# A change to a kernel

A Trainium2 kernel in Tile. Each change is traced through the code before it is run; then its result is given, and at the end why.

## The inputs

From the reference program:

~~~python
kernel_name = 'mk_decoder_postln_d1_seqx_r4_4ad5f7'
~~~

The reference program's inputs, by name, type and shape:

~~~text
x: float32 [16, 256, 256]
ctx_1024: float32 [16, 77, 256]
mask_BxSxS2_if1: int32 [16, 256, 77]
L0_attn_Wq: float32 [256, 1024]
L0_attn_Wk: float32 [256, 1024]
L0_attn_Wv: float32 [256, 1024]
L0_attn_Wo: float32 [1024, 256]
L0_attn_Wa: float32 [256, 16]
L0_attn_ba: float32 [16]
L0_xattn_Wq: float32 [256, 256]
L0_xattn_bq: float32 [256]
L0_xattn_Wk: float32 [256, 256]
L0_xattn_bk: float32 [256]
L0_xattn_Wv: float32 [256, 256]
L0_xattn_bv: float32 [256]
L0_xattn_Wo: float32 [256, 256]
L0_xattn_bo: float32 [256]
L0_ffn_router_w: float32 [8, 256]
L0_ffn_gate_w: float32 [8, 256, 512]
L0_ffn_gate_b: float32 [8, 512]
L0_ffn_up_w: float32 [8, 256, 512]
L0_ffn_up_b: float32 [8, 512]
L0_ffn_down_w: float32 [8, 512, 256]
L0_ffn_down_b: float32 [8, 256]
~~~

## The kernel

This version passes the check below. Parts that the changes do not touch are left out, as marked.

~~~python
import itertools
from contextlib import ExitStack
import concourse.bass as bass
import concourse.tile as tile
from concourse import mybir
from concourse.masks import make_identity
from concourse._compat import with_exitstack
F32 = mybir.dt.float32
F16 = mybir.dt.float16
BF16 = mybir.dt.bfloat16
I32 = mybir.dt.int32
U32 = mybir.dt.uint32
# ... lines 13 to 15 left out
PSUM = bass.MemoryType.PSUM
DRAM = bass.MemoryType.DRAM
P = 128
NB = 16
T = 256
NTOK = NB * T
D = 256
H = 16
DH = 64
NU = 8
TU = 512
NK = 77
E = 8
FF = 512
NPG = NTOK * 2 // 256 + E - 1
# ... lines 31 to 33 left out
SA = 16.0
SO = 32.0
SX = 16.0
SV = 32.0
SG = 16.0
# ... lines 39 to 51 stand in the diff
    make_identity(nc, ident)
    ident16 = const.tile([P, P], F16, name="ident16")
    dve.tensor_copy(ident16, ident)
# ... lines 55 to 58 left out
    xs = dram.tile([NPG * 256, XROW], I32, name="xs")
    wscr = dram.tile([E * P, WROW], I32, name="wscr")
    wscr16 = wscr.bitcast(F16)
    ys = dram.tile([2 * NTOK + P, D], F32, name="ys")
    qd = [dram.tile([2, D, T], F16, name=f"qd{i}") for i in range(NB)]
    kd = [dram.tile([2, D, 2 * NK], F16, name=f"kd{i}") for i in range(NU)]
# ... lines 65 to 71 stand in the diff
        dve.bn_aggr(mv, st)
# ... lines 73 to 78 stand in the diff
    wk = ab.enter_context(tc.tile_pool(name="wk", bufs=2))
    ps = ab.enter_context(tc.tile_pool(name="ps", bufs=1, space=PSUM))
    def split_weight(src, shape, scale, name, chunks, axis=2):
        hi = wA.tile(shape, F16, name=name + "h")
        lo = wA.tile(shape, F16, name=name + "l")
        def piece(c):
            n = shape[2] // chunks
            s = slice(c * n, (c + 1) * n)
            st = wk.tile([P, shape[1], n], F32, name="wst", tag="wst", bufs=2)
# ... lines 88 to 91 left out
    wq = split_weight(a["wq"], [P, 2, H * DH], SA, "wq", 4)
    wkk = split_weight(a["wk"], [P, 2, H * DH], SA, "wk", 4)
    wv = split_weight(a["wv"], [P, 2, H * DH], SA, "wv", 4)
    wo = split_weight(a["wo"], [P, 8, D], SO, "wo", 4)
    cq = split_weight(a["cwq"], [P, 2, D], SX, "cq", 1)
    ck = split_weight(a["cwk"], [P, 2, D], SX, "ck", 1)
    cv = split_weight(a["cwv"], [P, 2, D], SV, "cv", 1)
    co = split_weight(a["cwo"], [P, 2, D], SV, "co", 1)
    rw = split_weight(a["rw"], [P, 2, E], SG, "rw", 1)
    xT = {}
# ... lines 102 to 115 stand in the diff
            for i, j in ((0, 0), (0, 1), (1, 0)):
                pe.matmul(out_, lhsT=lk(l[i], k), rhs=rk(r[j], k),
                          start=start and n == 0, stop=stop and n == 3 * nk - 1)
                n += 1
    wa_f = wA.tile([P, 2, 32], F32, name="wa_f")
    pool.memset(wa_f, 0.0)
    sp.dma_start(wa_f[:, :, 0:H], a["wa"].rearrange("(k p) h -> p k h", p=P))
    bab = wA.tile([P, 1], F32, name="bab")
    pool.memset(bab, 0.0)
    for g in range(4):
        sp.dma_start(bab[32 * g:32 * g + H, :], a["ba"])
    dve.tensor_scalar(bab, bab, 2.0, None, ALU.add)
# ... lines 128 to 304 stand in the diff
    bks = wA.tile([P, 2], F32, name="bks")
    sp.dma_start(bks, a["bk"])
    bv_b = wA.tile([P, D], F32, name="bv_b")
    sp.dma_start(bv_b, a["bv"].broadcast_to([P, D]))
    KX = []
    idk = wA.tile([NK, NK], F16, name="idk")
    dve.tensor_scalar(idk, ident[0:NK, 0:NK], 32768.0, None, ALU.mult)
# ... lines 312 to 381 stand in the diff
            act.copy(q2[:, 0, :], qf)
            pool.tensor_tensor(q2[:, 1, :], qf, q2[:, 0, :], ALU.subtract)
            sp.dma_start(qd[b][:, m * P:m * P + P, :].rearrange("j p n -> p j n"), q2)
            qx = wk.tile([P, 8, T], F16, name="QX", tag="QX", bufs=4)
            for r, j in ((0, 0), (16, 1), (32, 0)):
# ... lines 387 to 393 stand in the diff
        mp = wk.tile([P, 2, 3, H], F16, name="mp", bufs=2)
# ... lines 395 to 413 stand in the diff
        for m in range(2):
            sp.dma_start(QX[m][125:128, :, :], md[b].rearrange("(j h) t -> j h t", j=3)[:, 8 * m:8 * m + 8, :])
        for _ in range(IDLE):
# ... lines 417 to 464 stand in the diff
                       base=-1, channel_multiplier=-1)
    one16 = wA.tile([P, P], F16, name="one16")
    pool.memset(one16, 1.0)
    iota_i = wA.tile([P, NPG], I32, name="iota_i")
    pool.iota(iota_i, pattern=[[1, NPG]], base=0, channel_multiplier=0)
    iota_f = wA.tile([P, NPG], F32, name="iota_f")
# ... lines 471 to 473 left out
    ev = wA.tile([32, P], F16, name="ev")
    ei = wA.tile([32, 1], I32, name="ei")
    pool.iota(ei, pattern=[[0, 1]], base=0, channel_multiplier=1)
    dve.tensor_scalar(ei, ei, 7, None, ALU.bitwise_and)
    dve.tensor_copy(ev, ei.broadcast_to([32, P]))
    cum = wA.tile([P, 5, E], F16, name="cum")
# ... lines 480 to 499 stand in the diff
        for s in range(4):
            dve.max(top[:, s, :], lgs[:, s, :])
            dve.max_index(tix[:, s, :], top[:, s, :], lgs[:, s, :])
        ex = wk.tile([P, 4, E], F32, name="rex", bufs=1)
        dve.tensor_tensor(ex, top, top[:, :, 0:1].broadcast_to([P, 4, E]), ALU.subtract)
        act.activation(ex, ex, AF.Exp)
# ... lines 506 to 516 left out
        m = wk.tile([P, 2, 4, E], F16, name="mk", bufs=1)
        for k in range(2):
            dve.tensor_tensor(m[:, k], iota_f[:, 0:E].unsqueeze(1).broadcast_to([P, 4, E]),
                              tf[:, k].unsqueeze(2).broadcast_to([P, 4, E]), ALU.is_equal)
        ms = wk.tile([P, 4, E], F16, name="msum", bufs=1)
# ... lines 522 to 528 stand in the diff
        pe.matmul(rk[:, 0, :], lhsT=one16, rhs=c0, start=False, stop=True)
# ... lines 530 to 537 stand in the diff
        npf = wk.tile([P, 5, E], F32, name="npf", bufs=1)
        dve.tensor_copy(npf.rearrange("p s e -> p (s e)"), npi)
        new = wk.tile([P, 4, E], F32, name="new", bufs=1)
        dve.tensor_tensor(new, npf[:, 1:5], npf[:, 0:4], ALU.subtract)
        used = wk.tile([P, 1], F32, name="used", bufs=1)
        dve.tensor_reduce(used, npf[:, 0, :], AX.X, ALU.add)
        G = wk.tile([P, 4, E], F32, name="G", bufs=1)
# ... lines 545 to 558 left out
        sl = wk.tile([P, 2, 4 * E], F32, name="sl", bufs=1)
# ... lines 560 to 566 left out
        dve.tensor_reduce(sf, t2.rearrange("p k (s e) -> p k s e", e=E), AX.X, ALU.add)
        si = wk.tile([P, 2, 4], I32, name="si", bufs=2)
        dve.tensor_copy(si, sf)
        dg = wk.tile([32, 32], F32, name="dg", bufs=1)
        dve.tensor_tensor(dg, Gf[0:32, :], ident[0:32, 0:32], ALU.mult)
        gc = wk.tile([32, 1], F32, name="gc", bufs=1)
        dve.tensor_reduce(gc, dg, AX.X, ALU.add)
# ... lines 574 to 581 stand in the diff
        for s in range(4):
            px = rows[s]
            py = wk.tile([P, XROW], I32, name="py", bufs=2)
            dve.tensor_copy(py[:, 0:D].bitcast(F16), px[:, 0:D].bitcast(F16))
            for k, row in ((0, px), (1, py)):
                meta = row[:, D:D + 2]
                dve.tensor_copy(meta[:, 0:1], tok_i[:, k, 4 * u + s:4 * u + s + 1])
# ... lines 589 to 594 stand in the diff
    def clear_slots(i, n):
        r0, r1 = 2 * NPG * i // n, 2 * NPG * (i + 1) // n
        sp.dma_start(xs[r0 * P:r1 * P, :].rearrange("(s p) c -> p s c", p=P),
                     xz.unsqueeze(1).broadcast_to([P, r1 - r0, XROW]))
    def expert(e):
        rows = slice(e * P, e * P + P)
        for off, src in ((0, a["gw"]), (2048, a["uw"]), (4096, a["dw"])):
            v = src[e].rearrange("(k p) f -> p k f", p=P)
            kk = v.shape[1]
            n = kk // 2
            for i in range(2):
                st = wk.tile([P, n, 1024 // kk], F32, name="wst2", tag="wst", bufs=2)
                sp.dma_start(st, v[:, i * n:i * n + n, :])
                w2 = wk.tile([P, 2, 512], F16, name="w2", tag="ex", bufs=3)
                sf = st.rearrange("p k f -> p (k f)")
                act.activation(w2[:, 0, :], sf, AF.Copy, scale=SG)
                dve.scalar_tensor_tensor(w2[:, 1, :], sf, SG, w2[:, 0, :], ALU.mult, ALU.subtract)
                sp.dma_start(wscr16[rows, off:off + 2048].rearrange("p (j f) -> p j f", j=2)[:, :, i * 512:i * 512 + 512], w2)
                yield
    def expert_biases():
        bt = wk.tile([P, E, 8], F32, name="bt", bufs=1)
        sp.dma_start(bt[:, :, 0:4], a["gb"])
        sp.dma_start(bt[:, :, 4:8], a["ub"])
        dve.tensor_scalar(bt[:, :, 4:8], bt[:, :, 4:8], SG, None, ALU.mult)
        sp.dma_start(wscr[:, 3072:3080].bitcast(F32).rearrange("(e p) c -> p e c", p=P), bt)
        pi = wk.tile([2, 1], F32, name="pi", bufs=1)
        pii = wk.tile([2, 1], I32, name="pii", bufs=1)
        pool.iota(pii, pattern=[[0, 1]], base=0, channel_multiplier=1)
        dve.tensor_scalar(pi, pii, -1.0, None, ALU.mult)
        zt = wk.tile([P, D], F16, name="zt", bufs=1)
        pool.memset(zt, 0.0)
        for e in range(E):
            df = wk.tile([2, D], F32, name="df", tag="qf", bufs=2)
            sp.dma_start(df, a["db"][:, e * D:e * D + D].broadcast_to([2, D]))
            dve.tensor_scalar(df, df, SG * SG, None, ALU.mult)
            dh = wk.tile([2, D], F16, name="dh", bufs=1)
            dve.tensor_copy(dh, df)
            dve.scalar_tensor_tensor(dh, dh, pi[:, 0:1], df, ALU.mult, ALU.add)
# ... lines 633 to 714 stand in the diff
    cp = ctx.enter_context(tc.tile_pool(name="cp", bufs=2))
    cs = ctx.enter_context(tc.tile_pool(name="cs", bufs=1, space=PSUM))
    lane = const.tile([P, 1], I32, name="lane")
# ... lines 718 to 720 left out
    wix = const.tile([P, NPG], I32, name="wix")
# ... lines 722 to 724 left out
    def page(g):
        Wi = cp.tile([P, WROW], I32, name="W", bufs=3)
        W = Wi.bitcast(F16)
# ... lines 728 to 736 left out
        xT = cp.tile([P, 2, 2, 256], F16, name="xT", bufs=2)
        for s in range(2):
            tp = cs.tile([P, 2, 2, P], F16, name="tp", tag="t", bufs=2)
# ... lines 740 to 743 left out
        for f in range(4):
            fs = slice(f * P, f * P + P)
# ... lines 746 to 752 left out
        hh = cp.tile([P, 4, 256], F16, name="hh", bufs=2)
# ... lines 754 to 765 left out
    def combine(i):
        y2 = cp.tile([P, 2, D], F32, name="y2", bufs=3)
        for k in range(2):
            sp.dma_start(y2[:, k, :], ys[k * NTOK + i * P:k * NTOK + i * P + P, :])
        x2t = cp.tile([P, D], F32, name="x2c", bufs=3)
        sp.dma_start(x2t, x2d[i * P:i * P + P, :])
# ... lines 772 to 778 stand in the diff
        page(g)
# ... lines 780 to 785 stand in the diff
    import concourse.bacc as bacc
    from concourse.bass_utils import run_bass_kernel_spmd
# ... lines 788 to 790 left out
    ctx_ = n["ctx_1024"].reshape(NB * NK, D)
# ... lines 792 to 809 left out
        feed[f"in_{k}_dram"] = v
        args[k] = nc.dram_tensor(f"in_{k}_dram", v.shape, mybir.dt.from_np(v.dtype), kind="ExternalInput").ap()
# ... lines 812 to 816 stand in the diff
~~~

## The check

Each version is built for the chip and then run in the instruction-level simulator with its race detector on. The run must end, and the outputs must be finite and agree with the reference within bounds. A version can fail by a data race, a semaphore race, a deadlock, NaN or inf, wrong values, a read of memory that it has not written, or a refusal by the build. The simulator fills memory that was never written with NaN and refuses most reads of bytes that still belong to an earlier tile. Tile gives a tile its slot at its first write; tiles of one tag take their slots in the order in which the code first writes them, while other ready work may be reordered; a deadlock over slots is found when the kernel is built. The race detector takes semaphore waits and drains, with what follows from them, as order. Queue order serves between TensorE's matmuls and transposes, except in the row-tile case below; on another engine it does not order a compute instruction's write after an earlier compute instruction's read, whatever the distance. It also counts as data races, when nothing orders them, two engines on one PSUM bank and 32-partition quadrant, reads included; two matmuls from different row tiles of one tiling mode into one bank and quadrant; and two Pool instructions in which different Q7 cores both read or both write the same 16 partitions, the cores being counted from each operand's start partition. A wait on an engine's compute instruction covers its earlier compute instructions. Most reads of SBUF or PSUM bytes last written under another tensor's name are refused, padding included.

## Change 1, to the kernel above

~~~diff
--- before.py
+++ after.py
@@ -39,13 +39,15 @@
 SP_ = 1.0 / 64.0
 UPTO = "C"
 IDLE = 3
-LAG = 8
-DCA = 2
+LAG = 0
 DCB = 5
+HEADS = [(2 * u + b, 2 * j + eo) for u in range(NU) for j in range(8) for b in range(2) for eo in range(2)]
+PIN = ("PE",)
 @with_exitstack
 def decoder(ctx: ExitStack, tc: tile.TileContext, a, out):
     nc = tc.nc
     act, dve, pool, pe, sp = nc.scalar, nc.vector, nc.gpsimd, nc.tensor, nc.sync
+    PLE = pool
     const = ctx.enter_context(tc.tile_pool(name="const", bufs=1))
     dram = ctx.enter_context(tc.tile_pool(name="dram", bufs=1, space=DRAM))
     ident = const.tile([P, P], F32, name="ident")
@@ -65,7 +67,7 @@
     md = [dram.tile([48, T], F16, name=f"md{i}") for i in range(NB)]
     pe_tab = const.tile([P, NPG], F32, name="pe_tab")
     pool.memset(pe_tab, 0.0)
-    def layernorm(src, dst, wp, tag):
+    def layernorm(src, dst, wp):
         st = wp.tile([P, 6], F32, name="bst", bufs=4)
         dve.bn_stats(st, src)
         mv = wp.tile([P, 2], F32, name="bmv", bufs=4)
@@ -73,6 +75,7 @@
         r = wp.tile([P, 1], F32, name="brs", bufs=4)
         dve.tensor_scalar(r, mv[:, 1:2], LN_EPS, None, ALU.add)
         pool.tensor_tensor(r, r, mhalf, ALU.pow)
+        yield
         dve.tensor_scalar(dst, src, mv[:, 0:1], r[:, 0:1], ALU.subtract, ALU.mult)
     ab = ExitStack()
     wA = ab.enter_context(tc.tile_pool(name="wA", bufs=1))
@@ -102,14 +105,18 @@
     def prep_x(u):
         xh = wk.tile([P, 2, TU], F16, name="xh", bufs=2)
         xl = wk.tile([P, 2, TU], F16, name="xl", bufs=2)
+        xT[u] = (xh, xl)
+        xf = []
         for b in range(2):
             t0 = u * TU + b * T
+            xf.append(wk.tile([P, 2, T], F32, name="xf", tag="wst", bufs=2))
+            sp.dma_start(xf[b], a["xT"][:, t0:t0 + T].rearrange("(k p) t -> p k t", p=P))
+        yield
+        for b in range(2):
             s = slice(b * T, b * T + T)
-            xf = wk.tile([P, 2, T], F32, name="xf", tag="wst", bufs=2)
-            sp.dma_start(xf, a["xT"][:, t0:t0 + T].rearrange("(k p) t -> p k t", p=P))
-            act.copy(xh[:, :, s], xf)
-            pool.tensor_tensor(xl[:, :, s], xf, xh[:, :, s], ALU.subtract)
-        xT[u] = (xh, xl)
+            act.copy(xh[:, :, s], xf[b])
+            pool.tensor_tensor(xl[:, :, s], xf[b], xh[:, :, s], ALU.subtract)
+            yield
     def mm3(out_, l, r, lk, rk, nk, start=True, stop=True):
         n = 0
         for k in range(nk):
@@ -128,177 +135,165 @@
     ones_t = wA.tile([P, 1], F32, name="ones_t")
     pool.memset(ones_t, 1.0)
     def decay(g):
-        z = ps.tile([P, T], F32, name="z", tag="m", bufs=2)
+        z = ps.tile([P, T], F32, name="z", tag="m", bufs=3)
         for i in range(4):
             b = 4 * g + i
             xd = wk.tile([P, 2, T], F32, name="xd", tag="wst", bufs=2)
             sp.dma_start(xd, a["xT"][:, b * T:(b + 1) * T].rearrange("(k p) t -> p k t", p=P))
             for k in range(2):
                 pe.matmul(z[32 * i:32 * i + 32, :], lhsT=wa_f[:, k, :], rhs=xd[:, k, :], start=k == 0, stop=k == 1)
+            yield
         zb = wk.tile([P, T], F32, name="zb", tag="ex", bufs=3)
         dve.tensor_scalar(zb, z, bab[:, 0:1], None, ALU.add)
         na = wk.tile([P, T], F32, name="na", tag="ex", bufs=3)
         dve.scalar_tensor_tensor(na, zb, -1.0, zb, ALU.mult, ALU.min)
         act.activation(na, na, AF.Exp)
         act.activation(na, na, AF.Ln, bias=1.0)
+        yield
         dve.scalar_tensor_tensor(zb, zb, 0.0, na, ALU.min, ALU.subtract)
         L = na
         dve.tensor_tensor_scan(L, ones_t.broadcast_to([P, T]), zb, 0.0, ALU.mult, ALU.add)
         sp.dma_start(lp[4 * g:4 * g + 4].rearrange("b h t -> (b h) t"), L)
-        lt = ps.tile([P, 2, P], F32, name="lt", tag="m", bufs=2)
+        yield
+        lt = ps.tile([P, 2, P], F32, name="lt", tag="m", bufs=3)
         for c in range(2):
             pe.transpose(lt[:, c, :], L[:, c * P:c * P + P], ident)
+        yield
         dve.tensor_scalar(LT[g], lt, -1.0, None, ALU.mult)
+        yield
     LT = [wA.tile([P, 2, P], F32, name=f"LT{g}") for g in range(4)]
     Lb = {}
     def load_decay(b, q):
         t = wk.tile([P, 4, T], F32, name="Lb", bufs=3)
         sp.dma_start(t, lp[b:b + 1, 4 * q:4 * q + 4, :].broadcast_to([P, 4, T]))
         Lb[b, q] = t
-    decays = []
-    def decay_head(b, h):
+    Dcs = {}
+    def decay_head(m):
+        b, h = HEADS[m]
+        if m % 32 % 8 in (0, 2):
+            load_decay(b, h // 4)
         Dc = wk.tile([P, 3, P], F32, name="Dc", bufs=DCB)
         lb, bias = Lb[b, h // 4], LT[b // 4][:, :, 32 * (b % 4) + h]
         act.activation(Dc[:, 0:2, :], lb[:, h % 4, :].rearrange("p (a t) -> p a t", a=2), AF.Exp, bias=bias[:, 0:1])
         act.activation(Dc[:, 2, :], lb[:, h % 4, P:T], AF.Exp, bias=bias[:, 1:2])
         pool.affine_select(out=Dc[:, 0:3:2, :], in_=Dc[:, 0:3:2, :], pattern=[[0, 2], [1, P]],
                            compare_op=ALU.is_ge, fill=0.0, base=0, channel_multiplier=-1)
-        return Dc
-    order = [(2 * u + b, 2 * j + eo) for u in range(NU) for j in range(8) for b in range(2) for eo in range(2)]
-    Dcs = {}
-    ahead = iter(order)
-    def next_decay():
-        k = next(ahead, None)
-        if k:
-            b, h = k
-            if h % 4 == 0:
-                load_decay(b, h // 4)
-            Dcs[k] = decay_head(b, h)
+        Dcs[m] = Dc
     x1 = {}
     bo_b = wA.tile([P, D], F32, name="bo_b")
     sp.dma_start(bo_b, a["bo"].broadcast_to([P, D]))
-    def attn(u):
+    QK, VV, Ss, Ws, Os, oT = {}, {}, {}, {}, {}, {}
+    def project_v(g, b):
+        u = g // 4
         xh, xl = xT[u]
-        oT = {}
-        def vproj(g):
-            Vh = wk.tile([P, 2, 2, 4, DH + 1], F16, name="Vh", bufs=2)
-            Vl = wk.tile([P, 2, 2, 4, DH + 1], F16, name="Vl", bufs=2)
-            pool.memset(Vh.rearrange("p b t h d -> p (b t h) d")[:, :, DH:DH + 1], 1.0)
-            pool.memset(Vl.rearrange("p b t h d -> p (b t h) d")[:, :, DH:DH + 1], 0.0)
-            fs = slice(g * 256, g * 256 + 256)
-            for b in range(2):
-                pv = ps.tile([P, 2, 256], F32, name="pv", tag="pj", bufs=3)
-                for tb in range(2):
-                    tk = slice(b * T + tb * P, b * T + tb * P + P)
-                    mm3(pv[:, tb, :], (xh, xl), wv, lambda x, k: x[:, k, tk], lambda w, k: w[:, k, fs], 2)
-                pv3 = pv.rearrange("p t (h d) -> p (t h) d", d=DH)
-                vh = Vh[:, b].rearrange("p t h d -> p (t h) d")[:, :, 0:DH]
-                vl = Vl[:, b].rearrange("p t h d -> p (t h) d")[:, :, 0:DH]
-                act.activation(vh, pv3, AF.Copy, scale=1.0 / SA)
-                dve.scalar_tensor_tensor(vl, pv3, 1.0 / SA, vh, ALU.mult, ALU.subtract)
-            return Vh, Vl
-        def qk(j):
-            fs = slice(j * P, (j + 1) * P)
-            parts = []
-            for w in (wq, wkk):
-                pj = ps.tile([P, TU], F32, name="pj", tag="pj", bufs=3)
-                mm3(pj, w, (xh, xl), lambda w_, k: w_[:, k, fs], lambda x, k: x[:, k, :], 2)
-                ex = wk.tile([P, TU], F32, name="ex", tag="ex", bufs=3)
-                act.activation(ex, pj, AF.Exp, scale=1.0 / SA)
-                dve.tensor_scalar(ex, ex, 1.0, SA, ALU.min, ALU.mult)
-                dve.scalar_tensor_tensor(ex, pj, 0.0, ex, ALU.max, ALU.add)
-                hh = wk.tile([P, TU], F16, name="hh", tag="hh", bufs=2)
-                ll = wk.tile([P, TU], F16, name="ll", tag="ll", bufs=4)
-                act.copy(hh, ex)
-                pool.tensor_tensor(ll, ex, hh, ALU.subtract)
-                parts.append((hh, ll))
-            (qh, ql), (kh, kl) = parts
-            KP = wk.tile([P, 2, TU], F16, name="KP", bufs=3)
-            QP = wk.tile([P, 2, TU], F16, name="QP", bufs=3)
-            lo_, up_ = slice(0, 64), slice(64, 128)
-            sp.dma_start(KP[lo_, 0, :], kh[lo_])
-            sp.dma_start(KP[up_, 0, :], kl[lo_])
-            sp.dma_start(QP[lo_, 0, :], qh[lo_])
-            sp.dma_start(QP[up_, 0, :], qh[lo_])
-            sp.dma_start(KP[up_, 1, :], kh[up_])
-            sp.dma_start(KP[lo_, 1, :], kl[up_])
-            sp.dma_start(QP[lo_, 1, :], qh[up_])
-            sp.dma_start(QP[up_, 1, :], qh[up_])
-            return KP, QP, ql
-        def head(b, g, pr, eo, KP, QP, ql, O, Vh, Vl):
-            h = 4 * g + 2 * pr + eo
-            rows = slice(64 * eo, 64 * eo + 64)
-            t0 = b * T
-            next_decay()
-            Dc = Dcs.pop((2 * u + b, h))
-            S = ps.tile([P, 384], F32, name="S", tag="sl", bufs=2)
-            for c, n, s0, q0 in ((0, 256, t0, t0), (256, 128, t0 + P, t0 + P)):
-                pe.matmul(S[:, c:c + n], lhsT=KP[:, eo, s0:s0 + P], rhs=QP[:, eo, q0:q0 + n],
-                          start=True, stop=False)
-                pe.matmul(S[:, c:c + n], lhsT=KP[rows, eo, s0:s0 + P], rhs=ql[rows, q0:q0 + n],
-                          start=False, stop=True)
-            W = Dc.rearrange("p a t -> p (a t)")
-            dve.scalar_tensor_tensor(W, S, SP_ / (SA * SA), W, ALU.mult, ALU.mult)
-            Wh = wk.tile([P, 384], F16, name="Wh", bufs=3)
-            Wl = wk.tile([P, 384], F16, name="Wl", bufs=3)
-            act.copy(Wh, W)
-            pool.tensor_tensor(Wl, W, Wh, ALU.subtract)
-            for tb in range(2):
-                o = O[:, tb, eo, :]
-                srcs = [(0, 0)] if tb == 0 else [(128, 0), (256, 1)]
-                mm = []
-                for c, sb in srcs:
-                    mm += [(Wh, Vh, c, sb), (Wh, Vl, c, sb), (Wl, Vh, c, sb)]
-                for i, (w_, v_, c, sb) in enumerate(mm):
-                    pe.matmul(o, lhsT=w_[:, c:c + P], rhs=v_[:, b, sb, h - 4 * g, :], start=i == 0, stop=i == len(mm) - 1)
-        def norm(b, g, pr, O):
-            rd = wk.tile([P, 2, 2], F32, name="rd", bufs=4)
-            dve.tensor_scalar(rd, O[:, :, :, DH], 1e-6 * SP_, None, ALU.add)
-            dve.reciprocal(rd, rd)
-            on = wk.tile([P, 2, 2, DH], F32, name="on", tag="on", bufs=3)
-            dve.tensor_tensor(on, O[:, :, :, 0:DH], rd.unsqueeze(3).broadcast_to([P, 2, 2, DH]), ALU.mult)
-            j = 2 * g + pr
-            tp = ps.tile([P, 2, P], F32, name="tp", tag="lo", bufs=1)
-            for tb in range(2):
-                pe.transpose(tp[:, tb, :], on[:, tb].rearrange("p h d -> p (h d)"), ident)
-            oh, ol = oT[b, j // 4]
-            act.copy(oh[:, :, j % 4, :], tp)
-            dve.tensor_tensor(ol[:, :, j % 4, :], tp, oh[:, :, j % 4, :], ALU.subtract)
-        ready = {}
-        def project(j):
-            ready[j] = qk(j)
-            if j % 2 == 0:
-                ready["v", j // 2] = vproj(j // 2)
-        def heads(j):
-            if j % 4 == 0:
-                for b in range(2):
-                    oT[b, j // 4] = [wk.tile([P, 2, 4, P], F16, name=n, tag=n, bufs=3) for n in ("oh", "ol")]
-            KP, QP, ql = ready.pop(j)
-            Vh, Vl = ready["v", j // 2]
-            for b in range(2):
-                O = ps.tile([P, 2, 2, DH + 1], F32, name="O", tag="lo", bufs=1)
-                for eo in range(2):
-                    head(b, j // 2, j % 2, eo, KP, QP, ql, O, Vh, Vl)
-                    yield
-                norm(b, j // 2, j % 2, O)
-                yield
-        def post(b, hf):
-            if hf == 0:
-                t0 = u * TU + b * T
-                x1b = wk.tile([P, 2, D], F32, name="x1b", bufs=4)
-                sp.dma_start(x1b, a["x"][t0:t0 + T, :].rearrange("(s p) d -> p s d", p=P))
-                x1[2 * u + b] = x1b
-            x1b = x1[2 * u + b]
-            y = ps.tile([P, 2, D], F32, name="y", tag="m", bufs=2)
-            for tb in range(2):
-                mm3(y[:, tb, :], oT[b, hf], wo, lambda o_, k: o_[:, tb, k, :], lambda w, k: w[:, 4 * hf + k, :], 4)
-                yield
-            dve.scalar_tensor_tensor(x1b, y, 1.0 / SO, x1b, ALU.mult, ALU.add)
-            if hf == 1:
-                for tb in range(2):
-                    layernorm(x1b[:, tb, :], x1b[:, tb, :], wk, "a")
-            yield
-        return project, heads, post
+        fs = slice(g % 4 * 256, g % 4 * 256 + 256)
+        pv = ps.tile([P, 2, 256], F32, name="pv", tag="pj", bufs=2)
+        for tb in range(2):
+            tk = slice(b * T + tb * P, b * T + tb * P + P)
+            mm3(pv[:, tb, :], (xh, xl), wv, lambda x, k: x[:, k, tk], lambda w, k: w[:, k, fs], 2)
+        yield
+        Vh = wk.tile([P, 2, 4, DH + 1], F16, name="Vh", bufs=4)
+        Vl = wk.tile([P, 2, 4, DH + 1], F16, name="Vl", bufs=4)
+        pool.memset(Vh.rearrange("p t h d -> p (t h) d")[:, :, DH:DH + 1], 1.0)
+        pool.memset(Vl.rearrange("p t h d -> p (t h) d")[:, :, DH:DH + 1], 0.0)
+        pv3 = pv.rearrange("p t (h d) -> p (t h) d", d=DH)
+        vh = Vh.rearrange("p t h d -> p (t h) d")[:, :, 0:DH]
+        vl = Vl.rearrange("p t h d -> p (t h) d")[:, :, 0:DH]
+        act.activation(vh, pv3, AF.Copy, scale=1.0 / SA)
+        dve.scalar_tensor_tensor(vl, pv3, 1.0 / SA, vh, ALU.mult, ALU.subtract)
+        VV[g, b] = (Vh, Vl)
+    def project(p, w, name):
+        u, j = p // 8, p % 8
+        fs = slice(j * P, (j + 1) * P)
+        pj = ps.tile([P, TU], F32, name="pj", tag="pj", bufs=2)
+        mm3(pj, w, xT[u], lambda w_, k: w_[:, k, fs], lambda x, k: x[:, k, :], 2)
+        yield
+        ex = wk.tile([P, TU], F32, name="ex", tag="ex", bufs=3)
+        act.activation(ex, pj, AF.Exp, scale=1.0 / SA)
+        dve.tensor_scalar(ex, ex, 1.0, SA, ALU.min, ALU.mult)
+        dve.scalar_tensor_tensor(ex, pj, 0.0, ex, ALU.max, ALU.add)
+        yield
+        hh = wk.tile([P, TU], F16, name="hh", tag="hh", bufs=2)
+        ll = wk.tile([P, TU], F16, name=name + "l", bufs=2 if name == "k" else 4)
+        act.copy(hh, ex)
+        pool.tensor_tensor(ll, ex, hh, ALU.subtract)
+        yield
+        lo_, up_ = slice(0, 64), slice(64, 128)
+        X = wk.tile([P, 2, TU], F16, name=name + "P", bufs=3)
+        sp.dma_start(X[lo_, 0, :], hh[lo_])
+        sp.dma_start(X[up_, 1, :], hh[up_])
+        x2_ = ll if name == "k" else hh
+        sp.dma_start(X[up_, 0, :], x2_[lo_])
+        sp.dma_start(X[lo_, 1, :], x2_[up_])
+        QK[p, name] = (X, ll)
+    def scores(m):
+        p, b, eo = m // 4, m // 2 % 2, m % 2
+        rows = slice(64 * eo, 64 * eo + 64)
+        (KP, _), (QP, ql) = QK[p, "k"], QK[p, "q"]
+        t0 = b * T
+        S = ps.tile([P, 384], F32, name="S", tag="sl", bufs=2)
+        for c, n, s0, q0 in ((0, 256, t0, t0), (256, 128, t0 + P, t0 + P)):
+            pe.matmul(S[:, c:c + n], lhsT=KP[:, eo, s0:s0 + P], rhs=QP[:, eo, q0:q0 + n],
+                      start=True, stop=False)
+            pe.matmul(S[:, c:c + n], lhsT=KP[rows, eo, s0:s0 + P], rhs=ql[rows, q0:q0 + n],
+                      start=False, stop=True)
+        Ss[m] = S
+    def weigh(m):
+        W = Dcs[m].rearrange("p a t -> p (a t)")
+        dve.scalar_tensor_tensor(W, Ss.pop(m), SP_ / (SA * SA), W, ALU.mult, ALU.mult)
+    def split(m):
+        W = Dcs.pop(m).rearrange("p a t -> p (a t)")
+        Wh = wk.tile([P, 384], F16, name="Wh", bufs=2)
+        Wl = wk.tile([P, 384], F16, name="Wl", bufs=2)
+        act.copy(Wh, W)
+        pool.tensor_tensor(Wl, W, Wh, ALU.subtract)
+        Ws[m] = (Wh, Wl)
+    def values(m):
+        p, b, eo = m // 4, m // 2 % 2, m % 2
+        if eo == 0:
+            Os[m // 2] = ps.tile([P, 2, 2, DH + 1], F32, name="O", tag="lo", bufs=1)
+        O = Os[m // 2]
+        Wh, Wl = Ws.pop(m)
+        Vh, Vl = VV[m // 8, b]
+        hq = m // 4 % 2 * 2 + eo
+        for tb in range(2):
+            mm = []
+            for c, sb in [(0, 0)] if tb == 0 else [(128, 0), (256, 1)]:
+                mm += [(Wh, Vh, c, sb), (Wh, Vl, c, sb), (Wl, Vh, c, sb)]
+            for i, (w_, v_, c, sb) in enumerate(mm):
+                pe.matmul(O[:, tb, eo, :], lhsT=w_[:, c:c + P], rhs=v_[:, sb, hq, :],
+                          start=i == 0, stop=i == len(mm) - 1)
+    def normalise(n):
+        p, b = n // 2, n % 2
+        j, u = p % 8, p // 8
+        O = Os.pop(n)
+        yield
+        rd = wk.tile([P, 2, 2], F32, name="rd", bufs=4)
+        dve.tensor_scalar(rd, O[:, :, :, DH], 1e-6 * SP_, None, ALU.add)
+        dve.reciprocal(rd, rd)
+        on = wk.tile([P, 2, 2, DH], F32, name="on", tag="on", bufs=2)
+        dve.tensor_tensor(on, O[:, :, :, 0:DH], rd.unsqueeze(3).broadcast_to([P, 2, 2, DH]), ALU.mult)
+        yield
+        tp = ps.tile([P, 2, P], F32, name="tp", tag="m", bufs=3)
+        for tb in range(2):
+            pe.transpose(tp[:, tb, :], on[:, tb].rearrange("p h d -> p (h d)"), ident)
+        yield
+        if j % 4 == 0:
+            oT[2 * u + b, j // 4] = [wk.tile([P, 2, 4, P], F16, name=n_, tag=n_, bufs=3) for n_ in ("oh", "ol")]
+        oh, ol = oT[2 * u + b, j // 4]
+        act.copy(oh[:, :, j % 4, :], tp)
+        dve.tensor_tensor(ol[:, :, j % 4, :], tp, oh[:, :, j % 4, :], ALU.subtract)
+    def post(bb, hf, tb):
+        if hf == 0 and tb == 0:
+            x1[bb] = wk.tile([P, 2, D], F32, name="x1b", bufs=4)
+            sp.dma_start(x1[bb], a["x"][bb * T:bb * T + T, :].rearrange("(s p) d -> p s d", p=P))
+        x1b = x1[bb][:, tb, :]
+        y = ps.tile([P, D], F32, name="y", tag="m", bufs=3)
+        mm3(y, oT[bb, hf], wo, lambda o_, k: o_[:, tb, k, :], lambda w, k: w[:, 4 * hf + k, :], 4)
+        yield
+        dve.scalar_tensor_tensor(x1b, y, 1.0 / SO, x1b, ALU.mult, ALU.add)
+        if hf == 1:
+            yield from layernorm(x1b, x1b, wk)
     bqs = wA.tile([P, 2], F32, name="bqs")
     sp.dma_start(bqs, a["bq"])
     dve.tensor_scalar(bqs, bqs, 0.25, None, ALU.mult)
@@ -312,70 +307,76 @@
     crow = wA.tile([1, 2, NK], F16, name="crow")
     pool.memset(crow[:, 0, :], 32768.0)
     pool.memset(crow[:, 1, :], 1.0)
-    for i in range(1):
-        t = wA.tile([P, 2, H, NK], F16, name=f"KX{i}")
-        t3 = t.rearrange("p b h n -> p (b h) n")
-        sp.dma_start(t3[48:48 + NK], idk.unsqueeze(1).broadcast_to([NK, 2 * H, NK]))
+    for i in range(2):
+        t = wA.tile([P, H, NK], F16, name=f"KX{i}")
+        sp.dma_start(t[48:48 + NK], idk.unsqueeze(1).broadcast_to([NK, H, NK]))
         for r, c in ((125, 0), (126, 1), (127, 1)):
-            sp.dma_start(t3[r:r + 1], crow[:, c:c + 1, :].broadcast_to([1, 2 * H, NK]))
+            sp.dma_start(t[r:r + 1], crow[:, c:c + 1, :].broadcast_to([1, H, NK]))
         KX.append(t)
     VX = {}
     def prep_ctx(u):
         n0 = 2 * u * NK
         cf = wk.tile([P, 2, 2 * NK], F32, name="cf", tag="wst", bufs=2)
         sp.dma_start(cf, a["ctxT"][:, n0:n0 + 2 * NK].rearrange("(k p) n -> p k n", p=P))
+        yield
         ch = wk.tile([P, 2, 2 * NK], F16, name="ch", bufs=1)
         cl = wk.tile([P, 2, 2 * NK], F16, name="cl", bufs=1)
         act.copy(ch, cf)
         dve.tensor_tensor(cl, cf, ch, ALU.subtract)
+        yield
         for m in range(2):
-            kp = ps.tile([P, 2 * NK], F32, name="kp", tag="m", bufs=2)
+            kp = ps.tile([P, 2 * NK], F32, name="kp", tag="m", bufs=3)
             mm3(kp, (ck[0], ck[1]), (ch, cl), lambda w, k: w[:, k, m * P:m * P + P], lambda x, k: x[:, k, :], 2)
-            kf = wk.tile([P, 2 * NK], F32, name="kf", tag="on", bufs=3)
+            yield
+            kf = wk.tile([P, 2 * NK], F32, name="kf", tag="on", bufs=2)
             dve.tensor_scalar(kf, kp, 1.0 / SX, bks[:, m:m + 1], ALU.mult, ALU.add)
             k2 = wk.tile([P, 2, 2 * NK], F16, name="k2", tag="q2", bufs=2)
             dve.tensor_copy(k2[:, 0, :], kf)
             dve.tensor_tensor(k2[:, 1, :], kf, k2[:, 0, :], ALU.subtract)
             sp.dma_start(kd[u][:, m * P:m * P + P, :].rearrange("j p n -> p j n"), k2)
-        kx = KX[0].rearrange("p b h n -> p h b n")
         for b in range(2):
-            for r, j in ((0, 0), (16, 0), (32, 1)):
-                sp.dma_start(KX[0][r:r + 16, b, :, :],
-                             kd[u][j, :, b * NK:b * NK + NK].rearrange("(h r) n -> r h n", r=16))
-        for b in range(2):
-            vp = ps.tile([NK, D], F32, name="vp", tag="m", bufs=2)
+            vp = ps.tile([NK, D], F32, name="vp", tag="m", bufs=3)
             mm3(vp, (ch, cl), cv, lambda x, k: x[:, k, b * NK:b * NK + NK], lambda w, k: w[:, k, :], 2)
-            vf = wk.tile([NK, D], F32, name="vf", tag="on", bufs=3)
+            yield
+            vf = wk.tile([NK, D], F32, name="vf", tag="on", bufs=2)
             dve.scalar_tensor_tensor(vf, vp, 1.0 / SV, bv_b[0:NK], ALU.mult, ALU.add)
-            vx = wk.tile([NK, 2, H, 17], F16, name="vx", bufs=3)
+            vx = wk.tile([NK, 2, H, 17], F16, name="vx", bufs=4)
             pool.memset(vx[:, 0, :, 16:17], 1.0)
             pool.memset(vx[:, 1, :, 16:17], 0.0)
             vf3 = vf.rearrange("p (h d) -> p h d", d=16)
             dve.tensor_copy(vx[:, 0, :, 0:16], vf3)
             dve.tensor_tensor(vx[:, 1, :, 0:16], vf3, vx[:, 0, :, 0:16], ALU.subtract)
             VX[2 * u + b] = vx
+        yield
     def xattn(b, x2):
+        u = b // 2
+        for r, j in ((0, 0), (16, 0), (32, 1)):
+            sp.dma_start(KX[b % 2][r:r + 16, :, :],
+                         kd[u][j, :, b % 2 * NK:b % 2 * NK + NK].rearrange("(h r) n -> r h n", r=16))
         x1b, vx = x1[b], VX[b]
-        kx = KX[0]
+        kx = KX[b % 2]
         x1h = wk.tile([P, 2, T], F16, name="x1h", bufs=2)
         x1l = wk.tile([P, 2, T], F16, name="x1l", bufs=2)
+        mi = wk.tile([NK, T], I32, name="mi", tag="qf", bufs=2)
+        sp.dma_start(mi, a["maskT"][b])
+        tps = []
         for tb in range(2):
-            tp = ps.tile([P, 2, P], F32, name="tp", tag="m", bufs=2)
+            tp = ps.tile([P, 2, P], F32, name="tp", tag="m", bufs=3)
             for k in range(2):
                 pe.transpose(tp[:, k, :], x1b[:, tb, k * P:k * P + P], ident)
+            yield
             s = slice(tb * P, tb * P + P)
             act.copy(x1h[:, :, s], tp)
             dve.tensor_tensor(x1l[:, :, s], tp, x1h[:, :, s], ALU.subtract)
             pool.tensor_tensor(x1b[:, tb, :], x1b[:, tb, :], bo_b, ALU.add)
-            yield
-        mi = wk.tile([NK, T], I32, name="mi", tag="qf", bufs=2)
-        sp.dma_start(mi, a["maskT"][b])
         mb = wk.tile([NK, T], F16, name="mb", bufs=2)
         dve.tensor_scalar(mb, mi, 0.0, -32768.0, ALU.is_equal, ALU.mult)
+        yield
         QX = []
         for m in range(2):
-            qp = ps.tile([P, T], F32, name="qp", tag="m", bufs=2)
+            qp = ps.tile([P, T], F32, name="qp", tag="m", bufs=3)
             mm3(qp, cq[0:2], (x1h, x1l), lambda w, k: w[:, k, m * P:m * P + P], lambda x, k: x[:, k, :], 2)
+            yield
             qf = wk.tile([P, T], F32, name="qf", tag="qf", bufs=2)
             dve.tensor_scalar(qf, qp, 0.25 / SX, bqs[:, m:m + 1], ALU.mult, ALU.add)
             q2 = wk.tile([P, 2, T], F16, name="q2", tag="q2", bufs=2)
@@ -387,7 +388,6 @@
                 sp.dma_start(qx[r:r + 16, :, :], qd[b][j, m * P:m * P + P].rearrange("(h r) t -> r h t", r=16))
             sp.dma_start(qx[48:48 + NK, :, :], mb.unsqueeze(1).broadcast_to([NK, 8, T]))
             QX.append(qx)
-            yield
         for _ in range(IDLE):
             yield
         mx = wk.tile([P, 2, H], F32, name="mx", bufs=2)
@@ -395,19 +395,21 @@
         for tb in range(2):
             s = slice(tb * P, tb * P + P)
             for h0, n in ((0, 6), (6, 6), (12, 4)):
-                sc = ps.tile([P, 6, NK], F32, name="sc", tag="m", bufs=2)
+                sc = ps.tile([P, 6, NK], F32, name="sc", tag="m", bufs=3)
                 for i in range(n):
-                    pe.matmul(sc[:, i, :], lhsT=QX[(h0 + i) // 8][0:125, (h0 + i) % 8, s], rhs=kx[0:125, b % 2, h0 + i, :], start=True, stop=True)
+                    pe.matmul(sc[:, i, :], lhsT=QX[(h0 + i) // 8][0:125, (h0 + i) % 8, s], rhs=kx[0:125, h0 + i, :], start=True, stop=True)
+                yield
                 dve.tensor_reduce(mx[:, tb, h0:h0 + n], sc[:, 0:n, :], AX.X, ALU.max)
-                yield
         r1 = wk.tile([P, 2, H], F32, name="mr", bufs=2)
         dve.tensor_scalar(mp[:, :, 0, :], mx, -1.0 / 32768.0, None, ALU.mult)
         dve.scalar_tensor_tensor(r1, mp[:, :, 0, :], -32768.0, mx, ALU.mult, ALU.subtract)
         dve.tensor_copy(mp[:, :, 1, :], r1)
         dve.tensor_tensor(mp[:, :, 2, :], r1, mp[:, :, 1, :], ALU.subtract)
-        tm = ps.tile([48, 2, P], F16, name="tm", tag="m", bufs=2)
+        yield
+        tm = ps.tile([48, 2, P], F16, name="tm", tag="m", bufs=3)
         for tb in range(2):
             pe.transpose(tm[:, tb, :], mp[:, tb].rearrange("p j h -> p (j h)"), ident16)
+        yield
         ms = wk.tile([48, T], F16, name="ms", bufs=2)
         dve.tensor_copy(ms, tm.rearrange("p a t -> p (a t)"))
         sp.dma_start(md[b], ms)
@@ -417,48 +419,61 @@
             yield
         ch = wk.tile([P, 2, 2, P], F16, name="oxh", bufs=2)
         cl = wk.tile([P, 2, 2, P], F16, name="oxl", bufs=2)
-        for m in range(2):
-            pp = []
-            for hp in range(4 * m, 4 * m + 4):
-                st = ps.tile([NK, 2, T], F32, name="st", tag="m", bufs=2)
-                for i in range(2):
-                    pe.matmul(st[:, i, :], lhsT=kx[:, b % 2, 2 * hp + i, :], rhs=QX[m][:, (2 * hp + i) % 8, :], start=True, stop=True)
-                pt = wk.tile([NK, 2, T], F32, name="pt", tag="ex", bufs=3)
-                ph = wk.tile([NK, 2, T], F16, name="ph", bufs=5)
-                pl = wk.tile([NK, 2, T], F16, name="pl", bufs=5)
-                act.activation(pt, st, AF.Exp)
-                act.activation(ph, st, AF.Exp)
-                dve.tensor_tensor(pl, pt, ph, ALU.subtract)
-                pp.append((ph, pl))
-                yield
-            O2 = ps.tile([P, 2, 8, 17], F32, name="O2", tag="m", bufs=2)
+        pp = []
+        def finish(m):
+            O2 = ps.tile([P, 2, 8, 17], F32, name="O2", tag="m", bufs=3)
             for tb in range(2):
                 s = slice(tb * P, tb * P + P)
                 for h in range(8):
-                    ph, pl = pp[h // 2]
+                    ph, pl = pp[4 * m + h // 2]
                     for n, (w_, j) in enumerate(((ph, 0), (ph, 1), (pl, 0))):
                         pe.matmul(O2[:, tb, h, :], lhsT=w_[:, h % 2, s], rhs=vx[:, j, 8 * m + h, :], start=n == 0, stop=n == 2)
+            yield
             rd = wk.tile([P, 2, 8], F32, name="rd2", bufs=2)
             dve.reciprocal(rd, O2[:, :, :, 16])
-            on = wk.tile([P, 2, 8, 16], F32, name="on2", tag="on", bufs=3)
+            on = wk.tile([P, 2, 8, 16], F32, name="on2", tag="on", bufs=2)
             dve.tensor_tensor(on, O2[:, :, :, 0:16], rd.unsqueeze(3).broadcast_to([P, 2, 8, 16]), ALU.mult)
-            tp = ps.tile([P, 2, P], F32, name="tp", tag="m", bufs=2)
+            yield
+            tp = ps.tile([P, 2, P], F32, name="tp", tag="m", bufs=3)
             for tb in range(2):
                 pe.transpose(tp[:, tb, :], on[:, tb].rearrange("p h d -> p (h d)"), ident)
+            yield
             act.copy(ch[:, m], tp)
             dve.tensor_tensor(cl[:, m], tp, ch[:, m], ALU.subtract)
-            yield
+        side = None
+        for hp in range(8):
+            st = ps.tile([NK, 2, T], F32, name="st", tag="m", bufs=3)
+            for i in range(2):
+                pe.matmul(st[:, i, :], lhsT=kx[:, 2 * hp + i, :], rhs=QX[hp // 4][:, (2 * hp + i) % 8, :], start=True, stop=True)
+            if side:
+                next(side, None)
+            yield
+            pt = wk.tile([NK, 2, T], F32, name="pt", tag="ex", bufs=3)
+            ph = wk.tile([NK, 2, T], F16, name="ph", bufs=5)
+            pl = wk.tile([NK, 2, T], F16, name="pl", bufs=5)
+            act.activation(pt, st, AF.Exp)
+            act.activation(ph, st, AF.Exp)
+            PLE.tensor_tensor(pl, pt, ph, ALU.subtract)
+            pp.append((ph, pl))
+            if hp == 3:
+                side = finish(0)
+        for _ in side:
+            yield
+        yield
+        for _ in finish(1):
+            yield
+        yield
         for tb in range(2):
-            y = ps.tile([P, D], F32, name="y", tag="m", bufs=2)
+            y = ps.tile([P, D], F32, name="y", tag="m", bufs=3)
             mm3(y, (ch, cl), co, lambda o_, k: o_[:, k, tb, :], lambda w, k: w[:, k, :], 2)
+            yield
             pre = x1b[:, tb, :]
             dve.scalar_tensor_tensor(pre, y, 1.0 / SV, x1b[:, tb, :], ALU.mult, ALU.add)
             x2t = wk.tile([P, D], F32, name="x2t", bufs=2)
-            layernorm(pre, x2t, wk, "b")
+            yield from layernorm(pre, x2t, wk)
             t0 = b * T + tb * P
             sp.dma_start((out if UPTO == "B" else x2d)[t0:t0 + P, :], x2t)
             x2.append(x2t)
-            yield
     tri = wA.tile([P, P], F16, name="tri")
     pool.memset(tri, 1.0)
     pool.affine_select(out=tri, in_=tri, pattern=[[1, P]], compare_op=ALU.is_ge, fill=0.0,
@@ -480,20 +495,25 @@
     pool.memset(cum, 0.0)
     cur = wA.tile([P, 5, E], F32, name="cur")
     pool.memset(cur, 0.0)
-    def token_rows(b, tb, x2t):
+    def token_rows(b, tb, x2t, lgs):
         s = 2 * (b % 2) + tb
         pxi = wk.tile([P, XROW], I32, name="px", tag="px", bufs=5)
         px = pxi.bitcast(F16)
         act.copy(px[:, 0:D], x2t)
         dve.tensor_tensor(px[:, D:2 * D], x2t, px[:, 0:D], ALU.subtract)
-        tp = ps.tile([P, 4, P], F16, name="tx", tag="m", bufs=2)
+        rows[b // 2].append(pxi)
+        yield
+        tp = ps.tile([P, 4, P], F16, name="tx", tag="m", bufs=3)
         for c in range(4):
             pe.transpose(tp[:, c, :], px[:, c * P:c * P + P], ident16)
+        yield
         xt = wk.tile([P, 4, P], F16, name="xt", bufs=2)
         act.copy(xt, tp)
-        lg = ps.tile([P, E], F32, name="lg", tag="m", bufs=2)
+        yield
+        lg = ps.tile([P, E], F32, name="lg", tag="m", bufs=3)
         mm3(lg, (0, 2), rw[0:2], lambda o_, k: xt[:, o_ + k, :], lambda w, k: w[:, k, :], 2)
-        return pxi, lg
+        yield
+        dve.tensor_scalar(lgs[:, s, :], lg, 1.0 / SG, None, ALU.mult)
     def route(u, rows, lgs):
         top = wk.tile([P, 4, 8], F32, name="top", bufs=1)
         tix = wk.tile([P, 4, 8], U32, name="tix", bufs=1)
@@ -522,7 +542,8 @@
         dve.tensor_tensor(ms, m[:, 0], m[:, 1], ALU.add)
         for s in range(4):
             dve.tensor_tensor(cum[:, s + 1, :], cum[:, s, :], ms[:, s, :], ALU.add)
-        rk = ps.tile([P, 2, 4 * E], F32, name="rk", tag="m", bufs=2)
+        yield
+        rk = ps.tile([P, 2, 4 * E], F32, name="rk", tag="m", bufs=3)
         c0 = cum[:, 0:4, :].rearrange("p s e -> p (s e)")
         m0, m1 = m[:, 0].rearrange("p s e -> p (s e)"), m[:, 1].rearrange("p s e -> p (s e)")
         pe.matmul(rk[:, 0, :], lhsT=tri, rhs=m0, start=True, stop=False)
@@ -530,8 +551,9 @@
         pe.matmul(rk[:, 1, :], lhsT=tri, rhs=m1, start=True, stop=False)
         pe.matmul(rk[:, 1, :], lhsT=one16, rhs=c0, start=False, stop=False)
         pe.matmul(rk[:, 1, :], lhsT=one16, rhs=m0, start=False, stop=True)
-        cb = ps.tile([P, 5 * E], F32, name="cb", tag="m", bufs=2)
+        cb = ps.tile([P, 5 * E], F32, name="cb", tag="m", bufs=3)
         pe.matmul(cb, lhsT=one16, rhs=cum.rearrange("p s e -> p (s e)"), start=True, stop=True)
+        yield
         npi = wk.tile([P, 5 * E], I32, name="npi", bufs=1)
         dve.tensor_scalar(npi, cb, 255.0, None, ALU.add)
         dve.tensor_scalar(npi, npi, 8, None, ALU.logical_shift_right)
@@ -574,8 +596,10 @@
         dve.tensor_scalar(gc, gc, -1.0, None, ALU.add)
         oh_ = wk.tile([32, NPG], F16, name="oneh", bufs=1)
         dve.tensor_scalar(oh_, iota_f[0:32, :], gc[:, 0:1], None, ALU.is_equal)
-        pp = ps.tile([P, NPG], F32, name="pp", tag="m", bufs=2)
+        yield
+        pp = ps.tile([P, NPG], F32, name="pp", tag="m", bufs=3)
         pe.matmul(pp, lhsT=ev, rhs=oh_, start=True, stop=True)
+        yield
         dve.tensor_tensor(pe_tab, pe_tab, pp, ALU.add)
         dve.tensor_copy(cum[:, 0, :], cum[:, 4, :])
         dve.tensor_copy(cur[:, 0, :], cur[:, 4, :])
@@ -589,6 +613,7 @@
                 dve.tensor_copy(meta.bitcast(F32)[:, 1:2], wt[:, k, s:s + 1])
                 pool.indirect_dma_start(out=xs[:], out_offset=bass.IndirectOffsetOnAxis(ap=si[:, k, s:s + 1], axis=0),
                                         in_=row, in_offset=None)
+                yield
     xz = wk.tile([P, XROW], I32, name="xz", tag="px", bufs=5)
     pool.memset(xz, 0)
     pool.iota(xz[:, D:D + 1], pattern=[[0, 1]], base=2 * NTOK, channel_multiplier=1)
@@ -633,82 +658,104 @@
             sp.dma_start(wscr16[e * P:e * P + 2, 6160:6416], dh)
             sp.dma_start(wscr16[e * P + 2:e * P + P, 6160:6416], zt[2:P, :])
     rows, lgs = {}, {}
-    def behind(u, b, post):
-        for _ in range(LAG * b):
-            yield
-        yield from post(b, 1)
-        bb = 2 * u + b
-        if UPTO == "A":
-            sp.dma_start(out[bb * T:(bb + 1) * T, :].rearrange("(s p) d -> p s d", p=P), x1[bb])
-            return
+    def behind(bb):
+        u, b = bb // 2, bb % 2
         x2 = []
         yield from xattn(bb, x2)
-        if UPTO == "C":
-            if b == 0:
-                rows[u], lgs[u] = [], wk.tile([P, 4, E], F32, name="lgs", bufs=2)
-            for tb in range(2):
-                px, lg = token_rows(bb, tb, x2[tb])
-                dve.tensor_scalar(lgs[u][:, 2 * b + tb, :], lg, 1.0 / SG, None, ALU.mult)
-                rows[u].append(px)
+        if UPTO != "C":
+            return
+        if b == 0:
+            rows[u], lgs[u] = [], wk.tile([P, 4, E], F32, name="lgs", bufs=2)
+        for tb in range(2):
+            yield from token_rows(bb, tb, x2[tb], lgs[u])
+        if b == 1:
+            yield
+            yield from route(u, rows.pop(u), lgs.pop(u))
+    def chain(*steps):
+        for f in steps:
+            yield from f()
+    def load_weights(ws, c):
+        def f():
+            for w in ws:
+                w[2](c)
                 yield
-        if b == 1:
-            if u + 1 < NU:
-                prep_ctx(u + 1)
-            yield
-            if UPTO == "C":
-                route(u, rows.pop(u), lgs.pop(u))
+        return f
+    live, streams = [], []
+    def advance(l):
+        for g in list(l):
+            if next(g, 0) == 0:
+                l.remove(g)
+    def start(g, l):
+        if next(g, 0) != 0:
+            l.append(g)
+    agenda = {}
+    def at(n, f, l=None):
+        agenda.setdefault(n, []).append((f, l))
+    for p in range(8 * NU):
+        at(4 * p - 10, lambda p=p: project(p, wq, "q"), live)
+        at(4 * p - 8, lambda p=p: project(p, wkk, "k"), live)
+    for g in range(4 * NU):
+        at(8 * g - 5, lambda g=g: project_v(g, 0), live)
+        at(8 * g - 1, lambda g=g: project_v(g, 1), live)
+    for u in range(NU):
+        n = 32 * u + 17
+        for hf in range(2):
+            for b in range(2):
+                for tb in range(2):
+                    at(n, lambda x=(2 * u + b, hf, tb): post(*x), live)
+                    n += 4 if u < NU - 1 or hf == 0 else 1
+            for b in range(2):
+                if hf == 1:
+                    at(32 * u + (40 if u < NU - 1 else 37) + 8 * b + LAG * b, lambda bb=2 * u + b: behind(bb), streams)
+        if u:
+            at(32 * u - 20, lambda u=u: prep_x(u), streams)
+        at(32 * u + 24, lambda u=u: prep_ctx(u), streams)
+    for g in range(1, 4):
+        at(32 * (2 * g - 1) - 2, lambda g=g: decay(g), streams)
+    for c in range(1, 4):
+        at(8 * c - 18, lambda c=c: chain(load_weights((wq, wkk, wv), c)), streams)
+    for c in range(4):
+        at(2 * c + 8, lambda c=c: chain(load_weights((wo,), c)), streams)
+    for i, w in enumerate((ck, cv, cq, co, rw)):
+        at(20 + i, lambda w=w: chain(load_weights((w,), 0)), streams)
+    if UPTO == "C":
+        for i in range(4):
+            at(40 + 8 * i, lambda i=i: chain(lambda: iter([clear_slots(i, 4)])), streams)
+        at(60, lambda: iter([expert_biases()]), streams)
     def weights():
         for e in range(E):
-            yield from expert(e)
-    prep_x(0)
+            for _ in expert(e):
+                for _ in range(3):
+                    yield
+    at(64, weights, streams)
+    w0 = [prep_x(0), decay(0)]
+    next(w0[0])
     wq[2](0)
     wkk[2](0)
+    for g in w0:
+        for _ in g:
+            pass
     wv[2](0)
-    decay(0)
-    for c in range(1, 4):
-        wq[2](c)
-        wkk[2](c)
-        wv[2](c)
-    for c in range(4):
-        wo[2](c)
-    for w in (cq, ck, cv, co, rw):
-        w[2](0)
-    prep_ctx(0)
-    for i in range(4):
-        clear_slots(i, 4)
-    expert_biases()
-    units = {0: attn(0)}
-    units[0][0](0)
-    streams = []
-    for _ in range(DCA):
-        next_decay()
-    def advance():
-        for st in list(streams):
-            if next(st, 0) == 0:
-                streams.remove(st)
-    wts = weights()
-    for i in range(8 * NU):
-        u, j = i // 8, i % 8
-        if j == 4 and u + 1 < NU:
-            prep_x(u + 1)
-            if u % 2 == 1:
-                decay((u + 1) // 2)
-        if j == 7 and u + 1 < NU:
-            units[u + 1] = attn(u + 1)
-        if i + 1 < 8 * NU:
-            units[(i + 1) // 8][0]((i + 1) % 8)
-        for n, _ in enumerate(units[u][1](j)):
-            advance()
-            if n == 0:
-                next(wts, None)
-        if j == 3:
-            streams.append(itertools.chain(units[u][2](0, 0), units[u][2](1, 0)))
-        if j == 7:
-            streams += [behind(u, b, units[u][2]) for b in range(2)]
-    while streams:
-        advance()
-    for _ in wts:
-        pass
+    NS = 32 * NU
+    n = -10
+    while n < NS + 8 or live or streams:
+        if 0 <= n + 2 < NS:
+            scores(n + 2)
+        if 0 <= n + 1 < NS:
+            split(n + 1)
+        advance(live)
+        if 0 <= n + 2 < NS:
+            weigh(n + 2)
+        advance(streams)
+        for f, l in agenda.pop(n, []):
+            start(f(), l)
+        if 0 <= n + 3 < NS:
+            decay_head(n + 3)
+        if 0 <= n < NS:
+            values(n)
+            if n % 2 == 1:
+                start(normalise(n // 2), live)
+        n += 1
     ab.close()
     if UPTO != "C":
         return
@@ -772,7 +819,8 @@
         o = cp.tile([P, D], F32, name="oc", bufs=3)
         dve.tensor_tensor(o, y2[:, 0, :], y2[:, 1, :], ALU.add)
         dve.tensor_tensor(o, o, x2t, ALU.add)
-        layernorm(o, o, cp, "c")
+        for _ in layernorm(o, o, cp):
+            pass
         sp.dma_start(out[i * P:i * P + P, :], o)
     done = 0
     for g in range(NPG):
@@ -780,6 +828,14 @@
         while done < NTOK // P and min(done + E - 1, NPG - 1) <= g:
             combine(done)
             done += 1
+def in_order(nc, tc):
+    last = {}
+    order = mybir.DependencyInfo(mybir.DependencyClass.NoSync, mybir.DependencyReason.DATA)
+    for i in list(nc.cur_bb.bb.instructions):
+        if i.engine in [getattr(mybir.EngineType, e) for e in PIN]:
+            if i.engine in last:
+                tc.add_manual_dep(i, last[i.engine], order, reason="order")
+            last[i.engine] = i.name
 _OUT = ("out_0_dram", (NB, T, D))
 def kernel(**inputs):
     import numpy as np
@@ -812,5 +868,6 @@
     o = nc.dram_tensor(_OUT[0], (NTOK, D), F32, kind="ExternalOutput").ap()
     with tile.TileContext(nc) as tc:
         decoder(tc, args, o)
+        in_order(nc, tc)
     r = run_bass_kernel_spmd(nc, [feed], core_ids=[0])
     return r.results[0][_OUT[0]].reshape(NB, T, D)
~~~

### Trace

1. The diff, hunk by hunk.
- Constants: LAG 0, DCA removed, HEADS and PIN added; PLE = pool.
- layernorm becomes a generator with one yield. prep_x holds both `xf` tiles (tag wst, bufs 2) across a yield.
- decay: yields, tag m bufs 3. decay_head takes m, loads `Lb`, fills `Dcs`.
- attn is replaced by project_v, project, scores, weigh, split, values, normalise, post. Tags: pj 2, sl 2, lo 1, m 3, on 2, Wh/Wl 2, kl 2, ql 4, Vh/Vl 4.
- KX becomes two `[P, H, NK]` tiles; prep_ctx and xattn yield; vx bufs 4; `pl` moves to Pool; `finish` is interleaved.
- token_rows and route become generators. The driver becomes an agenda over n. in_order adds NoSync edges between PE instructions.

2. PSUM: before, m 2 + pj 3 + sl 2 + lo 1 = 8 banks; after, 3 + 2 + 2 + 1 = 8. The largest tiles are `pv`, `pj` and `st` at 512 fp32, one bank each. This fits.

3. SBUF: with slots padded to 32 bytes, Vh/Vl go from 8320 bytes to 8448 (1056 * 4 * 2). KX is unchanged at 4928. Wh/Wl lose 1536 and on loses 1024; kl plus ql replace ll at +2048; vx adds 1088. The net is about +704 bytes; whether it fits depends on what the version before left free, which is not summed here.

4. Are Q and K ready before scores? For pair p, q starts at n = 4p-10 and its X is written at 4p-7; k is written at 4p-5. scores(4p) runs at n = 4p-2. For p=0 these are -7, -5 and -2. The last read is at 4p+1. Slot reuse for kP (3) comes at 4p+7, and for ql (4) at 4p+8. Closed.

5. Weights: `wq[2](0)`, wkk and wv chunk 0 precede the loop. Chunk c starts at 8c-18: c=1 at -10, -9, -8; first use is project p=2 at -2 and project_v(1) at 3. c=3 runs at 6, 7, 8; uses are at 14 and 19. wo finishes at 14, before post at 17. ck lands at 20, rw at 24; prep_ctx(0) uses ck at 26. No unwritten read.

6. V: project_v(g,0) finishes at 8g-4, (g,1) at 8g. values(8g) runs after advance in that step, and b=1 is needed at 8g+2. Four slots cover it.

7. Decay: `Dc` for m is made at n=m-3, weighed at m-2, split at m-1; three live of five. `m % 32 % 8 in (0, 2)` is exactly where b=0 and b=1 get a new q. decay(1) starts at 30 and writes LT at 37; decay_head(64) needs it at 61. decay(0) is drained before the loop.

8. O has one slot. values(1) completes it at n=1; normalise pops it, and at n=2 the live advance issues its reads, before values(2) writes the next O. The tp transposes run at 3, the oT copy at 4. The same order holds at n=255..258.

9. oT, three slots: (0,0) and (1,0) are written from n=4 and 6, (0,1) at 20, (1,1) at 22. Could (1,1) need a slot read only later? Its slot is (0,0), last read by post at 21, before 22. Next unit: (0,0) at 36 against a read at 29; (1,0) at 38 against 37; (0,1) at 52 against 45. In PE order every freeing read comes first.

10. post to xattn: hf=1 starts at 33, 37, 41, 45 and takes two advances, ending 35, 39, 43, 47. behind starts at 40 and 48. For u=7, posts at 33..36 end by 38, bb 14 starts at 37 (its own posts end at 36), bb 15 at 45. oT for b=1 is ready at 34, post at 35. Closed. x1b, four slots: reuse at 32u+81 and +89, last access about +75 and +83.

11. KX is persistent, so code order matters. xattn writes it in segment 0 and last reads it at hp=7, segment 26. The same parity recurs 32 steps later, 29 for u=7. kd[u] is written at about 32u+27 and 28, before behind at 32u+40. Rows 0:48, 48:125 and 125:128 are all written. VX uses two of four slots per unit, reused at +94, after +76.

12. ph has five slots. `finish(0)` issues its matmuls at hp=4, before ph4 is made, freeing ph0..3. In segment 28 the earlier stream issues O2(1) before the next stream writes its ph0: four plus one. O2 results go through on2 at 24 and 29; normalise's `on` is the other tenant, and PE transposes free both one step later. kf and vf land at 32u+27..30, away from on2 at 32u+32.

13. Does tag m form a cycle under the PE pin? decay's z stays open across n=94..97. behind(1) started at 48, and its segment 46 writes rk and cb at n=94. The three slots are then taken by rk, cb and the st of behind(2) at hp=3, and z takes the first one released. The tp at 95 waits for cb, rk or st: the printed readers of cb are DVE, such as `dve.tensor_scalar(npi, cb, ...)`, and those of st are ACT, needing no later PE instruction. The st, O2 and tm tiles at 95 are likewise released by ACT or DVE into free ex, ph, on, rd2 or ms slots. Lines 545 to 566 are left out, so the rk reader itself is unseen. No cycle is found in the printed lines.

14. Other held slots: prep_x takes both wst slots, and the following `wq[2](0)` waits on act.copy and Pool, which need nothing later. zb and na hold two ex slots; zb is freed by the scan without PE, so ex keeps moving. px: four rows of five slots; route(0) starts its scatters about 24 steps ahead of the next unit's rows and takes about 13.

15. clear_slots runs at 40..64, before the first scatter near 97. Rows are appended in order since b=1 starts 8 steps after b=0. lgs columns all land before route.

16. Driver end: agenda reaches 269 while NS+8 is 264, but behind(14), started at 261, keeps `streams` nonempty. No entry is skipped.

17. Operands: `pl, pt, ph` are SBUF tiles, legal for Pool. The row-64 matmuls of one S use the same rows; each S has its own bank. O and rk groups complete before the next start flag. The manual edge names the earlier PE instruction from the later one, agreeing with code order.

18. Forecast: no fault is certain. The riskiest new access is tag m under pinned PE at n=94..97, closed on the printed lines by the DVE read of cb. The residual risk is a slot deadlock at build. A pass is expected.

Verdict before the run: it passes the check (chance of passing: 80 in 100).

### Result

The version passed the check.

## Why change 1 passed

A near version deadlocked:

~~~text
DeadlockException: Deadlock detected!
Tile wst_212 (needed by I-213, InstDMACopy from kernel.py::91) is waiting for a slot of tag 'wst' (without tag= or offset=, a tile's tag is its name) of pool 'wk' (bufs=2); all of that tag's slots are held by xf_208, xf_210.
Tile x1b_5435 (needed by I-5436, InstDMACopy from kernel.py::289) is waiting for a slot of tag 'x1b' (without tag= or offset=, a tile's tag is its name) of pool 'wk' (bufs=4); all of that tag's slots are held by x1b_1237, x1b_1647, x1b_3005, x1b_3496.
If the tiles on a line above must be live at the same time, raise bufs= for their tag or give some of them another tag.
  line 869, in kernel: with tile.TileContext(nc) as tc:
~~~

From that version to this one:

~~~diff
--- before.py
+++ after.py
@@ -43,5 +43,5 @@
 DCB = 5
 HEADS = [(2 * u + b, 2 * j + eo) for u in range(NU) for j in range(8) for b in range(2) for eo in range(2)]
-PIN = ("PE", "Activation", "DVE", "Pool")
+PIN = ("PE",)
 @with_exitstack
 def decoder(ctx: ExitStack, tc: tile.TileContext, a, out):
~~~

The easiest place to break is the start. `next(w0[0])` makes `prep_x(0)` write both `xf` tiles, which fill the two slots of tag `wst`. Then `wq[2](0)` needs a third tile of that tag, while the reads that free the slots, `act.copy(xh[:, :, s], xf[b])` and the `pool.tensor_tensor` after it, stand later in the code.

`PIN = ("PE",)` keeps this right. The order of first writes within the tag puts both `xf` tiles before the weight tile, and ready ACT and Pool work may move ahead of it, so the `xf` reads can run early.

In the near version `in_order` also chains Activation, DVE and Pool. The weight piece's work on such an engine then precedes the `xf` reads, yet it needs `wst_212`, which waits for `xf_208` and `xf_210`. The message names exactly these three. Which pinned engine closes the cycle is likely Activation or Pool; the body of `piece` is left out. The `x1b` line is likely a consequence, since nothing behind the first cycle can advance.

The slot-order rule is Tile's, and the holders come from the message. PE may stay pinned because neither `xf` tile needs a PE instruction to be freed.

On a chip. No chip run of this version is shown, and a pass in the simulator leaves that open.

The trace in hindsight. The forecast was right. Step 14 decided it: `wq[2](0)` waits only on the ACT and Pool reads of `xf`. It did not say that those reads stand later in the code and need freedom to move ahead, which is the whole difference from the near version.

Step 14 is false in "about 24 steps ahead of the next unit's rows": the first scatter of `route(0)` is at n = 97 and unit 1's first row at 108, so 11; the scatters end at 104, which still closes it. Step 10's "about +75 and +83" recounts to +76 and +84, before reuse at +81 and +89.

Step 13 rested partly on left-out lines for the readers of `rk`; the result settles that doubt and the builder's acceptance of the manual edges in step 17.

To carry over. When a change fixes program order on engines, look for a tile whose slot is held by tiles read only later in the code, and check that the engines doing those reads remain free to run them first.
